# A change to a kernel

A Trainium2 kernel in raw Bass for eight cores. Each change is traced through the code before it is run; then its result is given, and at the end why.

## The inputs

From the reference program:

~~~python
kernel_name = 'mk_adaln_d1_jaxref_r8_7ec6e3'
~~~

The reference program's inputs, by name, type and shape, before any split over the cores:

~~~text
L0_attn_hidden_states: float32 [4, 1024, 256]
L0_attn_W_qkv: float32 [256, 8192]
L0_attn_W_z: float32 [256, 4096]
L0_attn_W_b: float32 [256, 32]
L0_attn_W_a: float32 [256, 32]
L0_attn_conv_w: float32 [8192, 4]
L0_attn_conv_b: float32 [8192]
L0_attn_dt_bias: float32 [32]
L0_attn_A_log: float32 [32]
L0_attn_norm_gamma: float32 [128]
L0_attn_W_out: float32 [4096, 256]
L0_ffn_w_gate_up: float32 [2048, 256]
L0_ffn_w_down: float32 [256, 1024]
L0_c: float32 [4, 256]
L0_wmod: float32 [256, 1536]
~~~

## The kernel

This version passes the check below. Parts that the changes do not touch are left out, as marked.

~~~python
from contextlib import ExitStack
from typing import NamedTuple
import numpy as np
import concourse.bass as bass
from concourse import mybir
F32 = mybir.dt.float32
BF16 = mybir.dt.bfloat16
ALU = mybir.AluOpType
ACT = mybir.ActivationFunctionType
CORES = 8
P = 128
BATCH, SEQ, D = 4, 1024, 256
KH, VH = 16, 32
C = 128
NC = 4
TOK = C * NC
HALVES = SEQ // TOK
NCC = HALVES * NC
KD = D // P
KEY_DIM = KH * P
# ... lines 21 to 24 left out
NU = 2 * NC
BL = 32
NBL = C // BL
SB = 16
NSB = C // SB
SOLVE_OPS = 2 * (SB - 1)
# ... lines 31 to 36 stand in the diff
VEC = (0, 1, 3, 4)
ITEMS = HALVES * KH
POOL_SETUP = 14
WC = KD * 2 * P + 2 * D
class Item(NamedTuple):
    n: int
    @property
    def full(self):
        return self.n % HALVES == 1
    @property
    def f(self):
        return self.n // HALVES
    @property
    def k(self):
        return self.n // HALVES
    @property
    def p(self):
        return self.n % 2
    @property
    def w(self):
        return self.f % 2
    @property
    def r(self):
        return self.n % RING
    @property
    def l(self):
        return self.n % 3
    @property
    def m(self):
        return self.n // 2
    @property
    def half(self):
        return self.n % HALVES
    @property
    def first(self):
        return 0 if self.full else 1
    def before(self, of_prefix, of_full):
        return of_prefix * (self.n - self.f) + of_full * self.f
    def part(self, i):
        return self.before(3, 4) + i - self.first + 1
    def tap(self, i, j):
        return self.before(9, 12) + 3 * (i - self.first) + j
def adaln_block(nc, x, has_prefix, w_qkv, w_ba_in, w_c, conv_in, dt_bias, a_log, gamma, w_gu, w_down, cond, w_mod, out):
    ctx = ExitStack()
    def sb(name, shape, dt=F32):
        return ctx.enter_context(nc.sbuf_tensor(name, shape, dt))
    def sem(name):
        return ctx.enter_context(nc.semaphore(name))
    def need(eng, sem, value):
        if value > 0:
            eng.wait_ge(sem, value)
    with ctx:
        mask_incl = sb("mask_incl", [P, P])
        mask_after = sb("mask_after", [P, P])
        ident = sb("ident", [P, P])
# ... lines 92 to 97 left out
        conv_par = sb("conv_par", [P, KH, 4, 5])
        w_ba = sb("w_ba", [P, KD, 2 * VH])
        dt_b = sb("dt_b", [P, VH])
        neg_exp_a = sb("neg_exp_a", [P, VH])
# ... lines 102 to 107 left out
        ht = [sb(f"ht{t}", [P, KD, TOK]) for t in range(HALVES)]
        stats = sb("stats", [P, NCC + NC, 6])
        mean_var = sb("mean_var", [P, NCC + NC, 2])
        rstd = sb("rstd", [P, NCC + NC])
        table = sb("table", [P, 5, NCC, VH])
        states = sb("states", [P, KH, 2 * P])
        tails = sb("tails", [P, KH, 4, TAIL])
# ... lines 115 to 121 left out
        pt = [sb(f"pt{r}", [P, NU, C]) for r in range(RING)]
        vs_all = sb("vs", [P, RING, NU, P])
        vs = [vs_all[:, r, :, :] for r in range(RING)]
        sca = [sb(f"sca{r}", [P, 8 * NC]) for r in range(RING)]
        lt = [sb(f"lt{l}", [P, NU, C]) for l in range(3)]
# ... lines 127 to 133 stand in the diff
        vt = sb("vt", [P, 2, TOK])
        ff_th = vt
        dec = sb("dec", [P, NU, C])
        kkm = sb("kkm", [P, NC, C])
        kqm = sb("kqm", [P, NC, C])
# ... lines 139 to 159 left out
        gt = sb("gt", [P, 2, P])
        got = sb("got", [P, 2, P])
        def flat(t):
            return t[:, :, :].rearrange("p a b -> p (a b)")
# ... lines 164 to 170 stand in the diff
        wgu_t = flat(cv_th).rearrange("p (k o) -> p k o", k=KD)
        wd_t = flat(raw)[:, 0:NI * D].rearrange("p (i d) -> p i d", i=NI)
        cond_rows = tmpq
        gate_sign = flat(lt[2])[:, 0:2 * D].rearrange("p (g d) -> p g d", g=2)
        au, th_b = (flat(lt[2])[:, 512 + i * NCC * VH:512 + (i + 1) * NCC * VH].rearrange("p (c h) -> p c h", c=NCC)
                    for i in range(2))
        a_abs, a_exp = (flat(kqm)[:, i * NCC * VH:(i + 1) * NCC * VH].rearrange("p (c h) -> p c h", c=NCC) for i in range(2))
# ... lines 178 to 183 stand in the diff
        X, Q, V, J = R = [ctx.enter_context(nc.psum_tensor(name, [P, 512], F32)) for name in ("x_", "q_", "v_", "j_")]
        names = """pool_setup in_small in_cond in_wmod in_x0 in_x1 in_x1_again in_ffn in_conv scratch_zero bank_zero
# ... lines 186 to 194 stand in the diff
        t16_ready q0_done q0_ready t32_done t32_ready
        mdiag t64_diag q1_done q1_ready m12_done t21_done m12_ready t21_ready q2_done q2_ready m2_done minv_ready
        s_masked ks_done qs_done r_ready tq_ready w_done ue_ready u_ready su_done pu_done s_upd o_ready
# ... lines 198 to 203 stand in the diff
            for t in range(ITEMS + 5):
                slot(*(item(t - stage) for stage in range(6)))
        def full(item):
            return item is not None and item.full
        def unit(h, c):
            return h * NC + c
        def scalar_of(a, which, c, h):
            return table[:, which, a.half * NC + c, 2 * a.k + h:2 * a.k + h + 1]
        block = ctx.enter_context(nc.Block())
        @block.sync
        def _(sp):
            sp.dma_start(xp, x[0]).then_inc(S["in_x0"], 16)
            sp.dma_start(cond_t[:, :], cond).then_inc(S["in_cond"], 16)
            sp.dma_start(w_mods, w_mod).then_inc(S["in_wmod"], 16)
            sp.dma_start(xt, x[1]).then_inc(S["in_x1"], 16)
            sp.dma_start(w_ba[:, :, :], w_ba_in).then_inc(S["in_small"], 16)
            with nc.allow_non_contiguous_dma(reason="small vectors, once"):
                sp.dma_start(gamma_c[:, :], gamma.rearrange("(p a) -> p a", a=1)).then_inc(S["in_small"], 16)
                sp.dma_start(prefix_flag[:, :], has_prefix).then_inc(S["in_small"], 16)
            sp.dma_start(dt_b[:, :], dt_bias.rearrange("(a h) -> a h", a=1).to_broadcast([P, VH])).then_inc(S["in_small"], 16)
            sp.dma_start(neg_exp_a[:, :], a_log.rearrange("(a h) -> a h", a=1).to_broadcast([P, VH])).then_inc(S["in_small"], 16)
            def load_wa(a):
                need(sp, S["proj_done"], (a.n - 1) * 4)
                sp.dma_start(wa[a.p][:, :, :], w_qkv[a.k]).then_inc(wa_in[a.p], 16)
            load_wa(Item(0))
            sp.dma_start(conv_par[:, :, :, :], conv_in).then_inc(S["in_conv"], 16)
            sp.wait_ge(S["pool_setup"], POOL_SETUP)
            sp.dma_start(t_scr, minv[0][0:NU * NBL, :, :].rearrange("p u i -> p (u i)")).then_inc(S["scratch_zero"], 16)
            sp.wait_ge(S["scratch_zero"], 16)
            def diagonal(b):
# ... lines 234 to 239 stand in the diff
                need(sp, S["lb_in"], n * 32)
                for b in range(NBL):
                    sp.dma_start(l_scr.rearrange("(u b) (j i) -> b j u i", b=NBL, i=BL)[b],
                                 lt[s.l][diagonal(b), :, diagonal(b)]).then_inc(S["lb_out"], 16)
                sp.wait_ge(S["lb_out"], (n + 1) * 16 * NBL)
                need(sp, S["solve_step"], (n - 1) * SOLVE_OPS)
                for half in range(2):
                    ps, hs = half_blocks(half)
                    sp.dma_start(blocks[s.p][ps, :].rearrange("u (j i) -> u j i", i=SB),
                                 l_scr.rearrange("u (j i) -> u j i", i=BL)[:, hs, hs]).then_inc(S["lb_in"], 16)
            def solved_back(v):
                n = v.n
                sp.wait_ge(S["solve_step"], (n + 1) * SOLVE_OPS)
                need(sp, S["t16_in"], n * 16)
                for half in range(2):
                    ps, hs = half_blocks(half)
                    sp.dma_start(t_scr.rearrange("u (c i) -> u c i", i=BL)[:, hs, hs],
                                 tinv[v.p][ps, :].rearrange("u (c i) -> u c i", i=SB)).then_inc(S["tb_out"], 16)
                sp.wait_ge(S["tb_out"], (n + 1) * 32)
                need(sp, S["t16_ready"], n)
                need(sp, S["t32_done"], n)
                sp.dma_start(t16t[:, :, :], t_scr.rearrange("(u b) (c i) -> (b c) u i", b=NBL, i=BL)).then_inc(S["t16_in"], 16)
            def load_wc(d):
                need(sp, S["y_done"], (d.f - 1) * NC)
                sp.dma_start(wc[d.w][:, :], w_c[d.k]).then_inc(wc_in[d.w], 16)
            def slot(a, s, v, d, c, o):
                if v is not None:
# ... lines 267 to 272 stand in the diff
                    blocks_out(a)
            slots(slot)
            sp.wait_ge(S["silu_done"], 7 * KH)
            sp.dma_start(wgu_t, w_gu).then_inc(S["in_ffn"], 16)
            sp.dma_start(wd_t, w_down).then_inc(S["in_ffn"], 16)
            sp.wait_ge(S["pu_done"], (KH - 1) * NC)
            sp.dma_start(xt, x[1]).then_inc(S["in_x1_again"], 16)
            sp.wait_ge(S["out_stored"], 16)
        @block.gpsimd
        def _(pool):
# ... lines 283 to 289 left out
            setup(pool.memset(ident[:, :], 0.0))
            setup(pool.memset(ones[:, :], 1.0), True)
            setup(pool.affine_select(out=ident[:, :], in_=ident[:, :], compare_op=ALU.not_equal, fill=1.0,
                                     base=0, pattern=[[-1, P]], channel_multiplier=1))
            for m in (mask_incl, mask_after):
                setup(pool.memset(m[:, :], 1.0))
            setup(pool.memset(eye_blocks[:, :], 0.0), True)
            setup(pool.affine_select(out=mask_incl[:, :], in_=mask_incl[:, :], compare_op=ALU.is_ge, fill=0.0,
                                     base=0, pattern=[[1, P]], channel_multiplier=-1))
            setup(pool.affine_select(out=mask_after[:, :], in_=mask_after[:, :], compare_op=ALU.is_gt, fill=0.0,
# ... lines 300 to 312 left out
            for t in range(HALVES):
                deviations(t, t * NC, (t + 1) * NC)
            pool.wait_ge(S["thb_ready"], 1)
            pool.tensor_scalar(table[:, BETA, :, :], th_b[:, :, :], 0.5, 0.5, ALU.mult, ALU.add).then_inc(S["beta_ready"], 1)
# ... lines 317 to 320 left out
            def head(a):
                pool.wait_ge(S["conv_tap"], a.before(9, 12))
                if a.full:
                    pool.wait_ge(S["tail_saved"], a.k + 1)
# ... lines 325 to 337 stand in the diff
                                   ALU.mult, ALU.mult).then_inc(S["tail_saved"], 1)
            def key_scalars(s):
                n, r = s.n, s.r
# ... lines 341 to 358 left out
                cs = slice(s.half * NC, (s.half + 1) * NC)
                for h in range(2):
                    pool.tensor_tensor(sca[r][:, NAA + h * NC:NAA + (h + 1) * NC], rk2[:, 2 * NC:3 * NC],
                                       table[:, BETA, cs, 2 * s.k + h], ALU.mult).then_inc(S["sc_ready"], 1)
                pool.wait_ge(S["sc_ready"], n * 2 + 2)
                for h in range(2):
                    pool.tensor_tensor(sca[r][:, NAR + h * NC:NAR + (h + 1) * NC], sca[r][:, NAA + h * NC:NAA + (h + 1) * NC],
                                       table[:, EXP_REST, cs, 2 * s.k + h], ALU.mult).then_inc(S["scal_k"], 1)
            def query_scalars(s):
# ... lines 368 to 378 left out
                cs = slice(s.half * NC, (s.half + 1) * NC)
                for h in range(2):
                    pool.tensor_tensor(sca[r][:, EGQ + h * NC:EGQ + (h + 1) * NC], sca[r][:, RQ:RQ + NC],
                                       table[:, EXP_G, cs, 2 * s.k + h], ALU.mult).then_inc(S["scq_ready"], 1)
# ... lines 383 to 411 left out
            def slot(a, s, v, d, c, o):
                if full(o):
                    step(o, 3)
                if a is not None:
                    head(a)
                if full(c):
# ... lines 418 to 424 stand in the diff
                    mask_state(c)
                if a is not None and not a.full:
                    save_tail(a)
# ... lines 428 to 438 left out
            deviations(HALVES, NCC, NCC + NC)
        @block.scalar
        def _(act):
# ... lines 442 to 444 left out
            act.activation(neg_exp_a[:, :], neg_exp_a[:, :], ACT.Exp).then_inc(S["a_decay"], 1)
            def modulate(t, dst, banks, v):
                act.wait_ge(S["mod_ready"], 3)
                for k in range(KD):
                    act.wait_ge(S["ht_psum"], t * KD + k + 1)
                    act.activation(dst[:, k, :], banks[k][:, :], ACT.Identity, bias=mod_t[:, v, k:k + 1],
                                   scale=mod_t[:, v + 1, k:k + 1]).then_inc(S["ht_ready"], 1)
            for t in range(HALVES):
                modulate(t, ht[t], R[2 * t:2 * t + 2], 0)
            ba = PB[0][:, :].rearrange("p (c h) -> p c h", c=NCC)
            act.wait_ge(S["ba_done"], 1)
            act.wait_ge(S["au_ready"], 1)
            act.activation(th_b[:, :, :], ba[:, :, 0:VH], ACT.Tanh, scale=0.5).then_inc(S["thb_ready"], 1)
            act.activation(a_abs, au[:, :, :], ACT.Abs).then_inc(S["abs_ready"], 1)
            act.wait_ge(S["abs_ready"], 1)
            act.activation(a_exp, a_abs, ACT.Exp, scale=-1.0).then_inc(S["aexp_ready"], 1)
# ... lines 461 to 463 left out
            act.wait_ge(S["cum_done"], 1)
            act.activation(table[:, EXP_G:EXP_ALL, :, :].rearrange("p e c h -> p (e c h)"), PB[1][:, :], ACT.Exp
                           ).then_inc(S["exp_ready"], 1)
            act.activation(table[:, EXP_ALL, :, :].rearrange("p c h -> p (c h)"), R[2][:, 0:NCC * VH], ACT.Exp
                           ).then_inc(S["exp_ready"], 1)
            act.wait_ge(S["in_conv"], 16)
            def evacuate(a, i):
                act.wait_ge(S["proj_done"], a.n * 4 + i + 1)
                if a.n > 0:
                    front = Item(a.n - 1)
                    act.wait_ge(S["silu_done"], front.part(max(i, front.first)))
                    if i == 0:
                        act.wait_ge(S["tail_saved"], a.n - a.f)
                if i < a.first:
                    act.activation(raw[:, i, TOK:TOK + TAIL], PB[i % 2][:, 0:TAIL], ACT.Copy).then_inc(S["raw_in"], 1)
                    return
# ... lines 480 to 491 stand in the diff
                act.wait_ge(S["conv_tap"], a.tap(i, 3))
                act.activation(th[:, i, :], cv[:, i, :], ACT.Tanh, scale=0.5).then_inc(S["th_ready"], 1)
            def k_rows(s):
# ... lines 495 to 497 left out
                act.activation(ktok[s.r][:, :, :], PB[1][:, :].rearrange("p (c i) -> p c i", c=NC), ACT.Copy
# ... lines 499 to 505 left out
            def k_products(s):
                act.wait_ge(S["kk_done"], s.n + 1)
                need(act, S["lt_ready"], s.n * NU)
                act.activation(kkm[:, :, :], PB[0][:, :].rearrange("p (c i) -> p c i", c=NC), ACT.Copy
                               ).then_inc(S["kkm_ready"], 1)
            def q_sums(s):
                act.wait_ge(S["qt_done"], s.f + 1)
                need(act, S["scal_q"], s.f * 3)
                for c in range(NC):
                    act.activation(squares[:, :, :], PB[0][:, c * P:(c + 1) * P].rearrange("p (a b) -> p a b", a=NC), ACT.Square,
                                   accum_out=sums[:, c:c + 1]).then_inc(S["ssq_ready"], 1)
                    act.wait_ge(S["ssq_ready"], s.f * NC + c + 1)
            def v_rows(s, h):
# ... lines 519 to 522 left out
                for c in range(NC):
                    act.activation(vs[r][:, unit(h, c), :], PB[h][:, c * P:(c + 1) * P], ACT.Copy,
                                   scale=sca[r][:, NK + c:NK + c + 1]).then_inc(S["vs_ready"], 1)
            def blocks_of(bank, rows=slice(0, P)):
                return bank[rows, 0:NU * BL].rearrange("p (u i) -> p u i", u=NU)
            def joined32(d):
                act.wait_ge(S["t32_done"], d.n + 1)
                need(act, S["q1_done"], d.n)
                act.activation(t32[:, :, :], blocks_of(J), ACT.Copy).then_inc(S["t32_ready"], 1)
# ... lines 532 to 537 left out
            def coupling32(d):
                act.wait_ge(S["q1_done"], d.n + 1)
                need(act, S["t21_done"], d.n)
                act.activation(q1s[:, :, :], blocks_of(J), ACT.Copy).then_inc(S["q1_ready"], 1)
# ... lines 542 to 547 left out
            def lower64(d):
                act.wait_ge(S["t21_done"], d.n + 1)
                act.activation(t64[BL:64, :, 0:BL], blocks_of(J, slice(BL, 64)), ACT.Copy).then_inc(S["t21_ready"], 1)
# ... lines 551 to 571 left out
            def new_values(c, j):
# ... lines 573 to 576 left out
                for h in range(2):
                    e = NAR + h * NC + j
                    act.activation(us_end[:, h, :], X[:, (2 + h) * P:(3 + h) * P], ACT.Copy, scale=sca[c.r][:, e:e + 1]
                                   ).then_inc(S["ue_ready"], 1)
                if c.full:
                    need(act, S["pu_done"], c.f * NC + j)
                    for h in range(2):
                        e = NAA + h * NC + j
                        act.activation(us[:, h, :], X[:, (2 + h) * P:(3 + h) * P], ACT.Copy, scale=sca[c.r][:, e:e + 1]
# ... lines 586 to 593 left out
            def flush(c, j):
                act.wait_ge(S["gtr_done"], c.f * NC + j + 1)
                need(act, S["y_done"], c.f * NC + j)
                act.activation(got[:, :, :], V[:, 0:2 * P].rearrange("p (h i) -> p h i", h=2), ACT.Copy,
                               scale=gamma_c[:, 0:1]).then_inc(S["got_ready"], 1)
            def slot(a, s, v, d, c, o):
# ... lines 600 to 622 left out
                    decayed_q(c, 3)
                if a is not None:
                    tanh(a, 1)
                if d is not None:
# ... lines 627 to 638 stand in the diff
                    flush(o, 3)
                if full(c):
                    flush(c, 0)
                    square_sums(c, 2)
# ... lines 643 to 673 left out
            modulate(HALVES, ht[1], R[0:2], 2)
            for i in range(NI):
                bank = PB[0] if i % 2 == 0 else R[2]
# ... lines 677 to 682 left out
        def _(dve):
            def layernorm(src, dst, t):
# ... lines 685 to 691 left out
                for c in range(NC):
                    e = t * NC + c
                    dve.tensor_scalar(dst[:, c, :], src[:, c, :], mean_var[:, e, 0:1], rstd[:, e:e + 1], ALU.subtract, ALU.mult
# ... lines 695 to 706 left out
            for t, (name, src) in enumerate((("in_x0", xp), ("in_x1", xt))):
                dve.wait_ge(S[name], 16)
                layernorm(src, hn[t], t)
# ... lines 710 to 717 left out
            ba = PB[0][:, :].rearrange("p (c h) -> p c h", c=NCC)
            dve.wait_ge(S["ba_done"], 1)
            dve.tensor_tensor(au[:, :, :], ba[:, :, VH:2 * VH], dt_b[:, :].unsqueeze(1).to_broadcast([P, NCC, VH]), ALU.add
                              ).then_inc(S["au_ready"], 1)
            dve.wait_ge(S["aln_ready"], 1)
            dve.wait_ge(S["au_ready"], 1)
            dve.scalar_tensor_tensor(out=au[:, :, :], in0=au[:, :, :], scalar=0.0, in1=a_ln,
                                     op0=ALU.max, op1=ALU.add).then_inc(S["g_mul"], 1)
            dve.wait_ge(S["g_mul"], 1)
# ... lines 727 to 732 stand in the diff
            dve.wait_ge(S["gate_step"], 1)
            dve.tensor_scalar(gate_sign[:, :, :], gate_sign[:, :, :], -1.0, None, ALU.add).then_inc(S["gate_step"], 1)
            dve.wait_ge(S["gate_step"], 2)
            dve.tensor_tensor(gate_b[:, :, :], rows, gate_sign[:, :, :], ALU.mult).then_inc(S["gate_step"], 1)
# ... lines 737 to 739 left out
            dve.tensor_reduce(out=ident_bl[:, :], in_=ident[:, :].rearrange("p (b c) -> p c b", c=BL), op=ALU.add,
                              axis=mybir.AxisListType.X).then_inc(S["eye_ready"], 1)
            dve.wait_ge(S["eye_ready"], 1)
            dve.tensor_copy(q0s[:, :, :], ident_bl[:, :].unsqueeze(1).to_broadcast([P, NU, BL])).then_inc(S["eye_ready"], 1)
            dve.tensor_reduce(out=second_half[:, :], in_=ident_bl[:, SB:BL], op=ALU.add, axis=mybir.AxisListType.X
# ... lines 745 to 748 left out
            def taps(a, lo, hi):
                for step in range(max(lo, 3 * a.first), hi):
                    i, j = step // TAIL, step % TAIL + 1
                    if j == 1:
                        dve.wait_ge(S["raw_in"], a.n * 4 + i + 1)
                        dve.wait_ge(S["conv_start"], a.part(i))
                        dve.wait_ge(S["head_ready"], a.n + 1)
                    else:
                        dve.wait_ge(S["conv_tap"], a.tap(i, j - 1))
                    dve.scalar_tensor_tensor(out=cv[:, i, :], in0=raw[:, i, TAIL - j:TAIL - j + TOK],
                                             scalar=conv_par[:, a.k, i, j:j + 1], in1=cv[:, i, :], op0=ALU.mult, op1=ALU.add
                                             ).then_inc(S["conv_tap"], 1)
            def silu(s, i):
# ... lines 762 to 771 left out
                dve.wait_ge(S["th_ready"], s.part(i))
                dve.scalar_tensor_tensor(out=dst, in0=th[:, i, :], scalar=1.0, in1=cv[:, i, :],
                                         op0=ALU.add, op1=ALU.mult).then_inc(S["silu_done"], 1)
            def mask_kq(s):
                dve.wait_ge(S["kq_done"], s.f + 1)
                dve.tensor_tensor(kqm[:, :, :], PB[1][:, :].rearrange("p (c i) -> p c i", c=NC),
                                  mask_incl[:, :].unsqueeze(1).to_broadcast([P, NC, C]), ALU.mult).then_inc(S["kqm_ready"], 1)
            def systems(s, h):
# ... lines 780 to 786 stand in the diff
                    u, e = unit(h, c), NAA + h * NC + c
                    dve.scalar_tensor_tensor(out=lt[s.l][:, u, :], in0=kkm[:, c, :], scalar=sca[s.r][:, e:e + 1],
                                             in1=dec[:, u, :], op0=ALU.mult, op1=ALU.mult).then_inc(S["lt_ready"], 1)
            def products(s, h):
# ... lines 791 to 793 left out
                dve.tensor_tensor(pt[s.r][:, us_, :], kqm[:, :, :], dec[:, us_, :], ALU.mult).then_inc(S["pt_ready"], 1)
            def solve(v, lo, hi):
# ... lines 796 to 802 left out
                for e in range(lo, hi):
                    j = e // 2
                    rows, cols = SB - 1 - j, j + 1
                    need(dve, S["solve_step"], base + e)
                    prod = solve_tmp[:, 0:rows * cols].rearrange("p (c i) -> p c i", i=rows)
                    if e % 2 == 0:
                        coef = block[:, j * SB + j + 1:(j + 1) * SB].unsqueeze(1).to_broadcast([NU * NSB, cols, rows])
                        row = inv[:, 0:cols, j:j + 1].to_broadcast([NU * NSB, cols, rows])
                        dve.tensor_tensor(prod, coef, row, ALU.mult).then_inc(S["solve_step"], 1)
                    else:
                        rest = inv[:, 0:cols, j + 1:SB]
# ... lines 814 to 819 left out
            def couplings16(d):
                dve.wait_ge(S["q0_done"], d.n + 1)
                dve.scalar_tensor_tensor(out=q0s[:, :, 0:SB], in0=J[:, 0:NU * SB].rearrange("p (u i) -> p u i", u=NU),
                                         scalar=second_half[:, 0:1],
                                         in1=ident_bl[:, 0:SB].unsqueeze(1).to_broadcast([P, NU, SB]), op0=ALU.mult, op1=ALU.add
                                         ).then_inc(S["q0_ready"], 1)
            def turned32(d):
                dve.wait_ge(S["t32_ready"], d.n + 1)
                need(dve, S["w_done"], (d.n - 1) * NC)
                for b in range(NBL):
                    blk = slice(b * BL, (b + 1) * BL)
                    dve.transpose(minv[d.p][blk, :, blk], J[blk, 0:NU * BL].rearrange("p (u i) -> p u i", u=NU)
                                  ).then_inc(S["mdiag"], 1)
            def right_side(c, j, h):
# ... lines 834 to 837 left out
                dve.scalar_tensor_tensor(out=rn[:, h, :], in0=X[:, h * P:(h + 1) * P],
                                         scalar=scalar_of(c, EXP_G, j, h), in1=vs[c.r][:, unit(h, j), :],
                                         op0=ALU.mult, op1=ALU.subtract).then_inc(S["r_ready"], 1)
# ... lines 841 to 970 left out
            def gated_add(dst, src, banks, gate, half_sem, done_sem):
                for i in range(2):
                    dve.tensor_tensor(y_tmp[:, 2 * i:2 * i + 2, :], banks[i][:, :].rearrange("p (c d) -> p c d", c=2),
                                      gate_b[:, gate, :].unsqueeze(1).to_broadcast([P, 2, D]), ALU.mult).then_inc(half_sem, 1)
# ... lines 975 to 977 left out
            dve.wait_ge(S["y_done"], KH * NC)
# ... lines 979 to 983 left out
            for i in range(NI):
                gate, up = (PB[0], PB[1]) if i % 2 == 0 else (R[2], R[3])
# ... lines 986 to 996 left out
        def _(pe):
            mm = pe.matmul
            def to_channels(t, src, banks):
                pe.wait_ge(S["hn_ready"], t * NC + NC)
                for k in range(KD):
                    for c in range(NC):
                        last = pe.transpose(banks[k][:, c * P:(c + 1) * P], src[:, c, k * P:(k + 1) * P], ident[:, :])
                    last.then_inc(S["ht_psum"], 1)
# ... lines 1005 to 1007 left out
            for i, v in enumerate(VEC):
                for hh in range(KD):
                    o = i * KD + hh
                    for k in range(KD):
                        last = mm(Y[0][:, o:o + 1], w_mods[:, k, v * D + hh * P:v * D + (hh + 1) * P], cond_silu[:, k:k + 1],
                                  start=(k == 0), stop=(k == KD - 1))
            last.then_inc(S["mod_done"], 1)
            to_channels(0, hn[0], R[0:2])
            pe.wait_ge(S["rows_ready"], KD)
            for i, v in enumerate((2, 5)):
                for k in range(KD):
                    last = mm(Y[1][:, i * D:(i + 1) * D], cond_rows[:, k, :], w_mods[:, k, v * D:(v + 1) * D],
                              start=(k == 0), stop=(k == KD - 1))
            last.then_inc(S["gates_done"], 1)
            to_channels(1, hn[1], R[2:4])
            pe.wait_ge(S["in_small"], 16 * 5)
            for t in range(HALVES):
                pe.wait_ge(S["ht_ready"], (t + 1) * KD)
                for c in range(NC):
                    o = (t * NC + c) * 2 * VH
                    for k in range(KD):
                        last = mm(PB[0][:, o:o + 2 * VH], ht[t][:, k, c * C:(c + 1) * C], w_ba[:, k, :],
                                  start=(k == 0), stop=(k == KD - 1))
            last.then_inc(S["ba_done"], 1)
            pe.wait_ge(S["g_ready"], 1)
            g_all = table[:, G_, :, :].rearrange("p c h -> p (c h)")
            for i, (m, o) in enumerate(((mask_incl, PB[1][:, 0:NCC * VH]), (mask_after, PB[1][:, NCC * VH:2 * NCC * VH]),
# ... lines 1035 to 1040 stand in the diff
            for y in Y:
                for g in range(2):
                    last = mm(y[:, g * D:(g + 1) * D], zeros[:, 0:P], zeros, start=True, stop=True, skip_group_check=True)
# ... lines 1044 to 1049 stand in the diff
                    if i == 0:
                        pe.wait_ge(wa_in[a.p], (a.m + 1) * 16)
                    if i < 2:
                        need(pe, S["vs_ready"], a.n * NU)
                    elif i - 2 < a.first:
                        pe.wait_ge(S["raw_in"], a.n * 4 + i - 1)
                    else:
                        pe.wait_ge(S["conv_start"], a.part(i - 2))
                last = mm(PB[i % 2][:, 0:tokens.stop - tokens.start], wa[a.p][:, k, i * P:(i + 1) * P], ht[a.half][:, k, tokens],
# ... lines 1059 to 1072 stand in the diff
                last.then_inc(S["kt_done"], 1)
# ... lines 1074 to 1080 stand in the diff
                    pe.wait_ge(S["silu_done"], s.part(1))
                for c in range(NC):
                    cs = slice(c * C, (c + 1) * C)
                    last = mm(PB[i][:, cs], kt[s.r][:, cs], rhs[:, cs], start=True, stop=True)
                last.then_inc(done, 1)
            def q_rows(s):
                pe.wait_ge(S["kkm_ready"], s.n + 1)
                pe.wait_ge(S["silu_done"], s.part(1))
                for c in range(NC):
                    last = pe.transpose(PB[0][:, c * P:(c + 1) * P], qt[s.r][:, c * C:(c + 1) * C], ident[:, :])
                last.then_inc(S["qt_done"], 1)
            def v_rows(s, h):
# ... lines 1093 to 1102 left out
                pe.wait_ge(S["silu_done"], s.part(2 + h))
                for c in range(NC):
                    last = pe.transpose(PB[h][:, c * P:(c + 1) * P], vt[:, h, c * C:(c + 1) * C], ident[:, :])
                last.then_inc(S["v_tr"], 1)
            def z_rows(c, i):
# ... lines 1108 to 1114 left out
                for j in (2 * i, 2 * i + 1):
                    for k in range(KD):
                        last = mm(V[:, j % 2 * 2 * P:(j % 2 + 1) * 2 * P], ht[1][:, k, j * C:(j + 1) * C], wz[c.w][:, k, :],
                                  start=(k == 0), stop=(k == KD - 1))
                last.then_inc(S["z_done"], 1)
            def to_value_channels(c, j):
# ... lines 1121 to 1125 left out
                for h in range(2):
                    last = pe.transpose(V[:, h * P:(h + 1) * P], gt[:, h, :], ident[:, :])
# ... lines 1128 to 1189 left out
            def states_in(c, j):
# ... lines 1191 to 1197 left out
                mm(X[:, 0:2 * P], kt[c.r][:, cs], states[:, c.k, :], start=True, stop=True).then_inc(S["ks_done"], 1)
                if c.full:
                    need(pe, S["o_ready"], c.f * NC + j)
                    mm(Q[:, 0:2 * P], qt[c.r][:, cs], states[:, c.k, :], start=True, stop=True).then_inc(S["qs_done"], 1)
            def w_rows(c, j):
                n = c.n
                pe.wait_ge(S["r_ready"], n * NU + 2 * j + 2)
                for h in range(2):
                    last = mm(X[:, (2 + h) * P:(3 + h) * P], minv[c.p][:, unit(h, j), :], rn[:, h, :], start=True, stop=True)
                last.then_inc(S["w_done"], 1)
            def chunk_out(c, j):
# ... lines 1209 to 1212 left out
                mm(X[:, 0:2 * P], ktok[c.r][:, j, :], us_end[:, :, :].rearrange("p h i -> p (h i)"), start=True, stop=True
                   ).then_inc(S["su_done"], 1)
                if c.full:
                    pe.wait_ge(S["pt_ready"], c.f * 2 + 2)
                    pe.wait_ge(S["tq_ready"], c.f * NU + 2 * j + 2)
                    for h in range(2):
                        last = mm(Q[:, (2 + h) * P:(3 + h) * P], pt[c.r][:, unit(h, j), :], us[:, h, :], start=True, stop=True)
# ... lines 1220 to 1224 left out
            def slot(a, s, v, d, c, o):
# ... lines 1226 to 1247 left out
                if a is not None:
                    parts(a, 3)
                if d is not None:
# ... lines 1251 to 1264 stand in the diff
                    states_in(d, 0)
                if a is not None:
                    gram(a, 0)
# ... lines 1268 to 1305 left out
            to_channels(HALVES, hn[0], R[0:2])
            pe.wait_ge(S["ht_ready"], (HALVES + 1) * KD)
            pe.wait_ge(S["in_ffn"], 32)
            for i in range(NI):
                pair = (PB[0], PB[1]) if i % 2 == 0 else (R[2], R[3])
                need(pe, S["ff_ready"], i - 1)
                for bank, o, done in ((pair[0], i, S["gate_done"]), (pair[1], NI + i, S["up_done"])):
                    for k in range(KD):
                        last = mm(bank[:, :], wgu_t[:, k, o * P:(o + 1) * P], ht[1][:, k, :], start=(k == 0), stop=(k == KD - 1))
# ... lines 1315 to 1322 left out
def build_program():
    nc = bass.Bass("TRN2", target_bir_lowering=False)
    def given(name, shape):
        return nc.dram_tensor(name, shape, F32, kind="ExternalInput").ap()
# ... lines 1327 to 1351 left out
def kernel(L0_attn_hidden_states, L0_attn_W_qkv, L0_attn_W_z, L0_attn_W_b, L0_attn_W_a, L0_attn_conv_w,
# ... lines 1353 to 1377 left out
    for core in range(CORES):
        b, half = divmod(core, HALVES)
# ... lines 1380 to 1389 left out
    for core in range(CORES):
        b, half = divmod(core, HALVES)
        out[b, half * TOK:(half + 1) * TOK] = res.results[core]["out"].transpose(1, 0, 2).reshape(TOK, D)
    return out
~~~

## The check

Each version is built for the chip and then run in the instruction-level simulator with its race detector on. The run must end, and the outputs must be finite and agree with the reference within bounds. A version can fail by a data race, a semaphore race, a deadlock, NaN or inf, wrong values, a read of memory that it has not written, or a refusal by the build. The simulator fills memory that was never written with NaN and refuses most reads of bytes that still belong to an earlier tile. The race detector takes semaphore waits and drains, with what follows from them, as order. Queue order serves between TensorE's matmuls and transposes, except in the row-tile case below; on another engine it does not order a compute instruction's write after an earlier compute instruction's read, whatever the distance. It also counts as data races, when nothing orders them, two engines on one PSUM bank and 32-partition quadrant, reads included; two matmuls from different row tiles of one tiling mode into one bank and quadrant; and two Pool instructions in which different Q7 cores both read or both write the same 16 partitions, the cores being counted from each operand's start partition. A wait on an engine's compute instruction covers its earlier compute instructions. Most reads of SBUF or PSUM bytes last written under another tensor's name are refused, padding included.

## Change 1, to the kernel above

~~~diff
--- before.py
+++ after.py
@@ -31,6 +31,7 @@
 EPS_NORM = 1e-6
 EPS_LN = 1e-5
 GATE_MIN = 0.25
+LOG_MIN = -1e30
 BETA, G_, EXP_G, EXP_REST, EXP_ALL = range(5)
 RQ, NK, NAA, EGQ, NAR = 0, NC, 2 * NC, 4 * NC, 6 * NC
 RING = 4
@@ -127,7 +128,8 @@
         blocks = [sb(f"blocks{p}", [NU * NSB, SB * SB]) for p in range(2)]
         tinv = [sb(f"tinv{p}", [NU * NSB, SB * SB]) for p in range(2)]
         minv = [sb(f"minv{p}", [P, NU, C]) for p in range(2)]
-        gm = sb("gm", [P, NU, C])
+        gm = [sb(f"gm{p}", [P, NU, C]) for p in range(2)]
+        g_rows = sb("g_rows", [P, HALVES, C])
         raw = sb("raw", [P, 4, TAIL + TOK])
         cv_th = sb("cv_th", [P, 8, TOK])
         cv, th = cv_th[:, 0:4, :], cv_th[:, 4:8, :]
@@ -164,7 +166,7 @@
         xp, xt = (flat(b).rearrange("p (c d) -> p c d", c=NC) for b in pt[0:2])
         ff_g = flat(pt[2]).rearrange("p (a t) -> p a t", a=2)
         w_mods = vs_all[:, 0:3, :, :].rearrange("p r u i -> p (r u i)").rearrange("p (k n) -> p k n", k=KD)
-        hn = [flat(b).rearrange("p (c d) -> p c d", c=NC) for b in (gm, lt[1])]
+        hn = [flat(b).rearrange("p (c d) -> p c d", c=NC) for b in (gm[0], lt[1])]
         x1 = flat(dec).rearrange("p (c d) -> p c d", c=NC)
         y_tmp = flat(pt[3]).rearrange("p (c d) -> p c d", c=NC)
         ff = vs_all[:, :, :, :].rearrange("p r u i -> p (r u i)").rearrange("p (i t) -> p i t", i=NI)
@@ -178,6 +180,7 @@
         a_ln = flat(kkm)[:, 0:NCC * VH].rearrange("p (c h) -> p c h", c=NCC)
         zeros = flat(us_end)
         l_scr = nc.dram_tensor("l_scratch", [NU * NBL, BL * BL], F32, kind="Internal").ap()
+        g_scr = nc.dram_tensor("g_scratch", [HALVES * KH, NU * C], F32, kind="Internal").ap()
         t_scr = nc.dram_tensor("t_scratch", [NU * NBL, BL * BL], F32, kind="Internal").ap()
         Y = [ctx.enter_context(nc.psum_tensor(f"y{i}", [P, 512], F32)) for i in range(2)]
         PB = [ctx.enter_context(nc.psum_tensor(f"pb{i}", [P, 512], F32)) for i in range(2)]
@@ -186,9 +189,10 @@
         cond_tanh a_decay neg_a silu_half cond_ready rows_ready mod_done gates_done mod_ready gate_step eye_ready y_zero
         ln_stats ln_eps ln_rstd hn_ready ht_psum ht_ready ba_done au_ready thb_ready abs_ready aexp_ready
         aln_ready g_ready g_mul cum_done exp_ready beta_ready
+        cum_rows rows_copied cum_cols cum_ready rows_out rows0 rows1 gm_sub
         x1_half x1_ready gate_done up_done th_ff ff_half ff_ready down_done down_half out_ready out_stored
         wa0 wa1 wc0 wc1
-        head_ready gm_ready proj_done raw_in conv_start conv_tap tail_saved d_done d_ready
+        head_ready gm_ready proj_done raw_in conv_start conv_tap tail_saved d_ready
         th_ready silu_done kk_done kq_done kkm_ready kqm_ready qt_done ssq_ready ssk_ready
         scal_k scal_q sc_ready scq_ready kt_done ktok_ready v_tr vs_ready lt_ready pt_ready
         lb_out lb_in tb_init solve_step tb_out t16_in
@@ -198,6 +202,7 @@
         z_done z_ready sg_ready og_ready sq_acc rr_eps rr_ready gt_ready gtr_done got_ready y_done"""
         S = {n: sem(n) for n in names.split()}
         wa_in, wc_in = [S["wa0"], S["wa1"]], [S["wc0"], S["wc1"]]
+        rows_in = [S["rows0"], S["rows1"]]
         def slots(slot):
             def item(n):
                 return Item(n) if 0 <= n < ITEMS else None
@@ -234,6 +239,19 @@
                 return slice(b * BL, (b + 1) * BL)
             def half_blocks(half):
                 return slice(half * NU * NBL, (half + 1) * NU * NBL), slice(half * SB, (half + 1) * SB)
+            for t in range(HALVES):
+                sp.wait_ge(S["rows_copied"], 1)
+                for c in range(NC):
+                    sp.dma_start(g_scr[t * KH:(t + 1) * KH, :].rearrange("k (h c i) -> c (k h) i", h=2, c=NC)[c],
+                                 g_rows[c * VH:(c + 1) * VH, t, :]).then_inc(S["rows_out"], 16)
+            sp.wait_ge(S["rows_out"], HALVES * NC * 16)
+            sp.wait_ge(S["ht_psum"], HALVES * KD)
+            def load_rows(a):
+                need(sp, S["d_ready"], a.n - 1)
+                row = a.half * KH + a.k
+                sp.dma_start(gm[a.p][:, :, :].rearrange("p u i -> p (u i)"),
+                             g_scr[row:row + 1, :].to_broadcast([P, NU * C])).then_inc(rows_in[a.p], 16)
+            load_rows(Item(0))
             def blocks_out(s):
                 n = s.n
                 sp.wait_ge(S["lt_ready"], n * NU + NU)
@@ -267,6 +285,7 @@
                     solved_back(v)
                 if a is not None and a.n + 1 < ITEMS:
                     load_wa(Item(a.n + 1))
+                    load_rows(Item(a.n + 1))
                 if full(s):
                     load_wc(s)
                 if a is not None:
@@ -325,13 +344,16 @@
                     pool.tensor_copy(raw[:, :, 0:TAIL], tails[:, a.k, :, :]).then_inc(S["head_ready"], 1)
                 else:
                     pool.memset(raw[:, :, 0:TAIL], 0.0).then_inc(S["head_ready"], 1)
-            def masked_g(a):
-                need(pool, S["ht_psum"], 2 * KD)
-                need(pool, S["d_done"], a.n * 2)
-                for h in range(2):
-                    for c in range(NC):
-                        pool.tensor_scalar(gm[:, unit(h, c), :], mask_incl[:, :], scalar_of(a, G_, c, h), 1.0,
-                                           ALU.mult, ALU.mult).then_inc(S["gm_ready"], 1)
+            def log_decays(a):
+                rows = gm[a.p][:, :, :].rearrange("p (h c) i -> p h c i", h=2)
+                cols = table[:, G_, a.half * NC:(a.half + 1) * NC, 2 * a.k:2 * a.k + 2].rearrange("p c h -> p h c")
+                pool.wait_ge(rows_in[a.p], a.m * 16 + 16)
+                pool.wait_ge(S["cum_ready"], 1)
+                pool.tensor_tensor(rows, rows, cols.unsqueeze(3).to_broadcast([P, 2, NC, C]), ALU.subtract
+                                   ).then_inc(S["gm_sub"], 1)
+                pool.wait_ge(S["gm_sub"], a.n + 1)
+                pool.tensor_scalar(gm[a.p][:, :, :], gm[a.p][:, :, :], 0.0, LOG_MIN, ALU.min, ALU.max
+                                   ).then_inc(S["gm_ready"], 1)
             def save_tail(a):
                 pool.wait_ge(S["raw_in"], a.n * 4 + 4)
                 pool.tensor_scalar(tails[:, a.k, :, :], raw[:, :, TOK:TOK + TAIL], prefix_flag[:, 0:1], 1.0,
@@ -418,7 +440,7 @@
                     step(c, 0)
                     gates(c, 1)
                 if a is not None:
-                    masked_g(a)
+                    log_decays(a)
                 if s is not None:
                     start_solver(s)
                 if c is not None and not c.full:
@@ -480,12 +502,11 @@
                 act.activation(raw[:, i, TAIL:TAIL + TOK], PB[i % 2][:, :], ACT.Copy).then_inc(S["raw_in"], 1)
                 act.activation(cv[:, i, :], PB[i % 2][:, :], ACT.Identity, bias=conv_par[:, a.k, i, 4:5],
                                scale=conv_par[:, a.k, i, 0:1]).then_inc(S["conv_start"], 1)
-            def decay(a, h):
-                act.wait_ge(S["d_done"], a.n * 2 + h + 1)
+            def decay(a):
+                act.wait_ge(S["gm_ready"], a.n + 1)
                 need(act, S["lt_ready"], a.n * NU)
                 need(act, S["pt_ready"], a.f * 2)
-                act.activation(dec[:, h * NC:(h + 1) * NC, :], PB[h][:, :].rearrange("p (c i) -> p c i", c=NC), ACT.Exp
-                               ).then_inc(S["d_ready"], 1)
+                act.activation(dec[:, :, :], gm[a.p][:, :, :], ACT.Exp).then_inc(S["d_ready"], 1)
             def tanh(a, i):
                 if i < a.first:
                     return
@@ -627,12 +648,11 @@
                     couplings64(d)
                 if a is not None:
                     evacuate(a, 3)
-                    decay(a, 0)
                 if d is not None:
                     joined128(d)
                 if a is not None:
                     tanh(a, 2)
-                    decay(a, 1)
+                    decay(a)
                 if full(d):
                     decayed_q(d, 0)
                 if full(o):
@@ -727,6 +747,11 @@
             dve.wait_ge(S["neg_a"], 1)
             dve.tensor_tensor(table[:, G_, :, :], au[:, :, :], neg_exp_a[:, :].unsqueeze(1).to_broadcast([P, NCC, VH]),
                               ALU.mult).then_inc(S["g_ready"], 1)
+            dve.wait_ge(S["cum_rows"], 1)
+            dve.tensor_copy(g_rows[:, :, :].rearrange("p t i -> p (t i)"), X[:, 0:HALVES * C]).then_inc(S["rows_copied"], 1)
+            dve.wait_ge(S["cum_done"], 1)
+            dve.wait_ge(S["cum_cols"], 1)
+            dve.tensor_copy(table[:, G_, :, :].rearrange("p c h -> p (c h)"), J[:, 0:NCC * VH]).then_inc(S["cum_ready"], 1)
             dve.wait_ge(S["gates_done"], 1)
             rows = Y[1][:, :].rearrange("p (g d) -> p g d", g=2)
             dve.tensor_scalar(gate_sign[:, :, :], rows, 0.0, 2.0, ALU.is_ge, ALU.mult).then_inc(S["gate_step"], 1)
@@ -780,7 +805,7 @@
                 n = s.n
                 if h == 0:
                     need(dve, S["q2_done"], n - 2)
-                    dve.wait_ge(S["d_ready"], n * 2 + 2)
+                    dve.wait_ge(S["d_ready"], n + 1)
                     dve.wait_ge(S["sc_ready"], n * 2 + 2)
                     dve.wait_ge(S["kkm_ready"], n + 1)
                 for c in range(NC):
@@ -1035,6 +1060,14 @@
                                         (ones, R[2][:, 0:NCC * VH]))):
                 last = mm(o, m[:, :], g_all, start=True, stop=True)
             last.then_inc(S["cum_done"], 1)
+            for t in range(HALVES):
+                last = mm(X[:, t * C:(t + 1) * C], table[:, G_, t * NC:(t + 1) * NC, :].rearrange("p c h -> p (c h)"),
+                          mask_incl[:, :], start=True, stop=True)
+            last.then_inc(S["cum_rows"], 1)
+            pe.wait_ge(S["rows_copied"], 1)
+            for t in range(HALVES):
+                last = pe.transpose(J[:, t * P:(t + 1) * P], g_rows[:, t, :], ident[:, :])
+            last.then_inc(S["cum_cols"], 1)
             pe.wait_ge(S["gate_step"], 3)
             pe.wait_ge(S["mod_ready"], 1)
             pe.wait_ge(S["bank_zero"], 1)
@@ -1044,6 +1077,7 @@
             last.then_inc(S["y_zero"], 1)
             pe.wait_ge(S["thb_ready"], 1)
             pe.wait_ge(S["exp_ready"], 2)
+            pe.wait_ge(S["cum_ready"], 1)
             def project(a, i, k):
                 tokens = slice(0, TOK) if i >= a.first else slice(TOK - TAIL, TOK)
                 if k == 0:
@@ -1059,14 +1093,9 @@
                           start=(k == 0), stop=(k == KD - 1))
                 if k == KD - 1:
                     last.then_inc(S["proj_done"], 1)
-            def decay(a, h):
-                pe.wait_ge(S["gm_ready"], a.n * NU + NU)
-                pe.wait_ge(S["conv_start"], a.part(2 + h))
-                mm(PB[h][:, :], mask_after[:, :], gm[:, h * NC:(h + 1) * NC, :].rearrange("p c i -> p (c i)"),
-                   start=True, stop=True).then_inc(S["d_done"], 1)
             def k_rows(s):
                 n = s.n
-                pe.wait_ge(S["d_ready"], n * 2 + 2)
+                pe.wait_ge(S["conv_start"], s.part(3))
                 pe.wait_ge(S["silu_done"], s.part(1) if not s.full else s.part(0))
                 for c in range(NC):
                     last = pe.transpose(PB[1][:, c * P:(c + 1) * P], kt[s.r][:, c * C:(c + 1) * C], ident[:, :])
@@ -1074,7 +1103,7 @@
             def gram(s, i):
                 rhs, done = ((kt[s.r], S["kk_done"]), (qt[s.r], S["kq_done"]))[i]
                 if i == 0:
-                    pe.wait_ge(S["d_ready"], s.n * 2 + 1)
+                    pe.wait_ge(S["conv_start"], s.part(2))
                     pe.wait_ge(S["silu_done"], s.part(1) if not s.full else s.part(0))
                 else:
                     pe.wait_ge(S["ktok_ready"], s.n + 1)
@@ -1251,14 +1280,10 @@
                     join64(d)
                 if c is not None:
                     chunk_out(c, 3)
-                if a is not None:
-                    decay(a, 0)
                 if d is not None:
                     make128(d)
                 if full(o):
                     project_out(o, 2)
-                if a is not None:
-                    decay(a, 1)
                 if full(c):
                     to_value_channels(c, 0)
                 if d is not None:
~~~

### Trace

1. Hunks in order.
 - `LOG_MIN = -1e30` is added.
 - `gm` becomes two buffers `gm0`, `gm1` of [P, 8, 128] fp32, and `g_rows` [P, 2, 128] is new.
 - `hn[0]` moves to `gm[0]`.
 - DRAM `g_scr` [32, 1024] is new.
 - Semaphores: `cum_rows rows_copied cum_cols cum_ready rows_out rows0 rows1 gm_sub` are added and `d_done` is removed.
 - SP: stores of `g_rows` to `g_scr`, then `load_rows` per item.
 - Pool: `masked_g` becomes `log_decays`.
 - ACT: `decay` is one Exp out of SBUF, one `d_ready` per item.
 - DVE: copies X to `g_rows` and J to `table[G_]`; `systems` waits for `n + 1`.
 - PE: `cum_rows` matmuls and `cum_cols` transposes; `decay` is removed; `k_rows` and `gram` wait on `conv_start`.

2. Space. `gm` grows by 4 KiB per partition and `g_rows` by 1 KiB. The total cannot be formed because many allocations (lines 92 to 97, 102 to 107, 115 to 121, 139 to 159) are left out. The semaphore count rises by 8 less 1, and roughly 150 names are listed, below the 256 on the core, of which some are reserved. PSUM stays at X, Q, V, J, two Y, two PB: 8 banks.

3. Values. `g_all` is `table[:, G_]`, [128 tokens, (c h)=256]. The `cum_rows` matmul for t takes lhsT [128 tokens, 4·32=128] and rhs `mask_incl` [128, 128]. The mask keeps i − p ≥ 0, so out[(c h), i] = Σ over p ≤ i of g[p]: the inclusive cumulative sum. Output goes to X columns t·128, total 256. DVE copies X[:, 0:256] to `g_rows` flat as (t i). Consistent.
 The transposes give J[:, t·128 + (c h)] = cum at token p, so columns run (t c h) = (8 chunks, 32), the order of `table[G_]`. The copy of 256 columns matches.

4. DRAM layout. Rows `g_scr[t*KH:(t+1)*KH]` = 16 rows of 1024, rearranged "k (h c i) -> c (k h) i". The merge (k h) needs stride k = 2 × stride h: k steps 1024, h steps 4·128 = 512. It merges with step 512, count 32. The source is `g_rows[c*32:(c+1)*32, t, :]`, partition order (c, head), head = 2k + h, matching `2 * a.k + h`. Item row `a.half*KH + a.k`, content (h c i), lands in `gm` as u = h·4 + c, agreeing with `unit`. `Item.half` = n % 2, so both indices lie in 0 to 31.

5. Decay value. gm[p, u, i] = cum[i] − cum[p], then min 0, max −1e30, then Exp. For i ≥ p it is the sum over p+1..i. The old form was mask_after.T @ (mask_incl·g): out[p,i] = Σ over q of mask_after[q,p]·[q ≤ i]·g[q]. With `is_gt` on the printed pattern, `mask_after` used as lhsT in the cumulative matmul for EXP_REST gives q > p, so for i ≥ p the two agree.
 For i < p the old sum was empty, giving exp 0 = 1. The new value is cum[i] − cum[p] = −Σ g over i+1..p, positive since g is negative, clipped by min 0 to 0: exp 0 = 1. Is g always nonpositive? `au` is max(x,0) + ln(1+exp(−|x|)), a softplus, times `neg_exp_a`, so yes. The same 1 as before emerges; masking remains as it was.
 Can inf arise? Cum is a finite sum of 128 terms; −1e30 guards it and exp gives 0. Cancellation error is relative fp32 on cum values; for large cum, error near 1e-5 on differences, small.

6. Does overwriting `table[G_]` disturb a reader? PE reads it for the cum matmuls and `cum_rows`. DVE waits `cum_rows`, `cum_done`, `cum_cols` before writing; `cum_rows` and `cum_cols` are PE increments after those reads. Old Pool `masked_g` was the other printed reader and is gone. `g_mul`/`g_ready` remain as before. The Pool `beta` write touches BETA only, and ACT writes EXP parts.

7. X and J at start-up. X is R[0], Q is R[1], V is R[2], J is R[3]. `to_channels(0)` used R[0:2] = X, Q; ACT `modulate` reads them. PE's `cum_rows` write to X follows `pe.wait_ge(S["ht_ready"], (t + 1) * KD)` for both t, so ACT's reads of X and J ended. The matmul `(ones, R[2]...)` uses V; ACT reads it for EXP_ALL, another bank. DVE reads X after `cum_rows`; does PE write X meanwhile? PE next waits `rows_copied`. J is written by transposes and read by DVE after `cum_cols`. PE's next use of J or X lies past `pe.wait_ge(S["cum_ready"], 1)`. Y zeroing touches Y only. DVE's X read while ACT reads PB[1] and V: distinct banks.

8. Start-up deadlock? PE: cum_done, cum_rows, waits rows_copied (DVE, after cum_rows), transposes, then `gate_step` 3. DVE: g_ready, cum_rows, copy, cum_done, cum_cols, copy, then gates_done (PE's earlier). No cycle. SP waits `pool_setup`, `scratch_zero`, then `rows_copied`, before `load_wa(Item(1))`. Does DVE's chain up to `rows_copied` need an SP transfer issued later? It needs x0, x1, small, cond, wmod; all are issued above. `load_wa(Item(0))` and `in_conv` are also earlier. Pool setup of 14 has no visible wait on these. `t_scr` zeroing reads `minv[0]`, unaffected.

9. `hn[0]` in `gm[0]`. Startup: DVE writes it, PE transposes it, and `load_rows(Item(0))` follows `sp.wait_ge(S["ht_psum"], HALVES * KD)` = 4, PE's completion. DVE's writes precede through `hn_ready`. "A read of bytes last written under another tensor's name" does not arise: `hn[0]` is a view of `gm0`. At the end `to_channels(HALVES, hn[0], R[0:2])` needs DVE to write `gm0` after the last even item, n=30. Its ACT reader finished before `d_ready` 31; DVE waited on `d_ready` 31 and 32 in `systems`, so DVE's later write is ordered. The SP load into `gm0` for n=30 is earlier.

10. `load_rows` cycle. Item 0: `need(d_ready, -1)` none, loads gm0, rows0 = 16. Slot t=0: `load_rows(Item(1))`, need 0. Slot t=1: Item(2) needs `d_ready` ≥ 1: decay(0) on ACT done, which follows Pool's `gm_ready` 1, covering Pool's accesses. Slot 30: Item(31) needs 30. ACT's decay for a.n−2 gives `d_ready` a.n−1: correct count. Pool waits `rows_in[p] >= m*16+16`: only one DMA per parity in flight, since the next waits on its consumption. Deadlock risk: SP in slot t waits `d_ready` t, produced by ACT in slot t−1. But SP in the same slot must afterwards issue `load_wc` and `blocks_out`. ACT slot t−1 `decay` follows `joined128(d)`, which needs t16 of d = t−4, SP's slot t−2 work (`solved_back`). Earlier SP work suffices. Items 0's slot-0 rows come before any slot.

11. Order of `g_scr` reads after writes: `rows_out` ≥ 2·4·16 = 128 exactly, all eight DMAs. The two-iteration `rows_copied` wait of 1 repeats harmlessly. DRAM read is a broadcast source, legal; the DMA's destination has 128 partitions and the source outer step is zero.

12. Pool ops. `tensor_tensor(rows, rows, cols)` on [P,2,4,128] from SBUF, `cols` dims h step 1, c step 32, broadcast 0. Four dimensions: partition plus three, within a 4-D layout. In place, same element. The second op waits `gm_sub` n+1. `table` via `cum_ready`. Output versus earlier readers: rows_in chains through `d_ready`. All operands start at partition 0, so cores match.

13. ACT `decay`: `dec` reuse waits `lt_ready` n·8 and `pt_ready` f·2, as before. It no longer touches PB. Exp is one write; DVE readers wait n+1 (`systems`); `products` follow on the same DVE after `systems`, so they inherit it.

14. PB hazards. Formerly `k_rows` waited `d_ready`, which covered ACT reading PB[1]. Now `conv_start` `s.part(3)`: for full, before + 4; ACT's Identity read of PB[1] for i=3 is its last access, and raw Copy precedes it in the ACT queue, covered. For `gram(s,0)`, PB[0], part(2) covers i=2. For prefix, first = 1: part(3) = 3, part(2) = 2; i=0 was an earlier Copy, covered. i=1 on PB[1] earlier still. The project k==0 wait for next item i<2 uses `vs_ready`, unchanged.

15. Did `d_ready` order something else, such as `kt` or `kkm`? `k_rows` writes PB[1], waits silu part for `kt`, and `ktok` is ACT's. The raw path is unaffected. `kkm`: ACT waits `lt_ready`. `kqm` aliases `a_abs`, `a_exp` at start-up only. `dec` aliases `x1` only at the end: written by DVE, read last by DVE in `products`.
 ACT ordering across slots: ACT waits `gm_ready` n+1 in slot n before tanh of part 3; Pool reaches `log_decays` after `head(a)`, `gates(c, 1)`, as with `masked_g` before. Previously ACT waited on PE's `decay`, which waited on `gm_ready`, so the Pool dependency is the same.

16. `zeros` is a view of `us_end`; `bank_zero` lies in an omitted line. If DVE zeroes a bank such as J there, the added transposes could overwrite it. PE waits `bank_zero` after the new matmuls; J is written only in columns 0 to 255. `joined32` reads `blocks_of(J)`, 8·32 = 256 columns, all partitions, and J was already written by `to_channels(1, hn[1], R[2:4])`. So a zeroing of J, if any, must follow `ht_ready` 4 on DVE or ACT; its place is unseen (line 737 to 739 is after the gate steps, which follow the new copies).

17. Forecast. No fault follows from the printed lines. The riskiest new access is the reload of `gm[a.p]`, closed by `need(sp, S["d_ready"], a.n - 1)`; the remaining doubts are the omitted space total and the omitted bank zeroing. A pass is expected.

Verdict before the run: it passes the check (chance of passing: 80 in 100).

### Result

The version passed the check. It also gave the right result on a Trainium2 chip.

## Why change 1 passed

A near version failed with a data race:

~~~text
PsumBankConflict: PSUM bank conflict (core 0): Activation READ(v_) and the earlier PE WRITE(v_) both use PSUM bank 6, partitions 0-31, and nothing orders them: the earlier instruction is PE instruction #57 and engine Activation is only synchronized with PE instructions through #55.
Prior Instruction I-12833 :  PE Matmult out=[dt.float32@v__set+384:[[512, 128], [1, 128]]] in=[dt.float32@mask_incl_set:[[128, 128], [1, 128]], dt.float32@table_set+384:[[1280, 128], [1, 128]]] start_tensor_calc=True stop_tensor_calc=True tile_size=(128, 128) tile_position=(0, 0)  update:S[cum_rows]++1
[cut]
~~~

From that version to this one (the hunks that bear on the fault; 5 others are left out):

~~~diff
--- before.py
+++ after.py
@@ -748,5 +749,5 @@
                               ALU.mult).then_inc(S["g_ready"], 1)
             dve.wait_ge(S["cum_rows"], 1)
-            dve.tensor_copy(g_rows[:, :, :].rearrange("p t i -> p (t i)"), V[:, 2 * P:4 * P]).then_inc(S["rows_copied"], 1)
+            dve.tensor_copy(g_rows[:, :, :].rearrange("p t i -> p (t i)"), X[:, 0:HALVES * C]).then_inc(S["rows_copied"], 1)
             dve.wait_ge(S["cum_done"], 1)
             dve.wait_ge(S["cum_cols"], 1)
@@ -1061,5 +1062,5 @@
             last.then_inc(S["cum_done"], 1)
             for t in range(HALVES):
-                last = mm(V[:, (2 + t) * P:(3 + t) * P], table[:, G_, t * NC:(t + 1) * NC, :].rearrange("p c h -> p (c h)"),
+                last = mm(X[:, t * C:(t + 1) * C], table[:, G_, t * NC:(t + 1) * NC, :].rearrange("p c h -> p (c h)"),
                           mask_incl[:, :], start=True, stop=True)
             last.then_inc(S["cum_rows"], 1)
~~~

The place most likely to break was the bank of the `cum_rows` matmuls. They are issued after `cum_done`, the last PE signal ACT waits for before it reads `R[2]`, which is V, for `EXP_ALL`. Nothing holds that read against a PE write issued before PE's wait on `exp_ready`.

The near version wrote them to `V[:, (2 + t) * P:(3 + t) * P]`. The message names the pair. PE #57 writes v at +384, which is (2+1)·128, so t = 1, and updates `cum_rows`. ACT is ordered with PE only through #55. Disjoint columns do not help: the check and the Trainium skill's PSUM page judge by bank and quadrant, not by address.

The passing version writes `X[:, t * C:(t + 1) * C]`. ACT's last earlier read of X, in `modulate(0, ...)`, is closed by PE's `pe.wait_ge(S["ht_ready"], (t + 1) * KD)`. DVE reads X after `cum_rows`, and PE then waits on `rows_copied`. ACT's next reads after `cum_done` are on `PB[1]` and V, which are other banks.

The DVE source moved with it. The old `V[:, 2 * P:4 * P]` would likely also have met ACT's read of V, as the check counts read against read; the message shown does not name that pair.

The trace in hindsight. Step 7 decided it: it put PE's `cum_rows` write to X after ACT's reads of X had ended, with ACT then on `PB[1]` and V; in the near version that write went to V, the bank ACT was still to read.

One step is false. Step 5 says "With `is_gt` on the printed pattern", but the pattern of `mask_after` is not printed; that of `mask_incl` is. The q > p meaning was assumed.

Step 2's "roughly 150" is loose: the list holds 136 names, still below the 256 on the core, of which some are reserved. The other counts hold on recount: 128 for `rows_out`, `d_ready` a.n−1, d = t−4.

Steps 2 (space), 8 (Pool setup), 9 (end of kernel), 13 (`products`) and 16 (`bank_zero`) leaned on left-out lines. The pass settles the space total and the bank-zero doubt for this build.

To carry over. When a change adds matmuls behind an existing completion signal, list which engines still read each PSUM bank after that signal, and compare whole bank and quadrant, not columns.
